# A change to a kernel

A Trainium2 kernel in raw Bass for eight cores. Each change is traced through the code before it is run; then its result is given, and at the end why.

## The inputs

The reference program's inputs, by name, type and shape, before any split over the cores:

~~~text
x: float32 [8, 128, 256]
ctx_2048: float32 [8, 128, 256]
mask_1xSxS2_ff0: float32 [1, 128, 128]
L0_xattn_Wq: float32 [256, 2048]
L0_xattn_bq: float32 [2048]
L0_xattn_Wk: float32 [256, 512]
L0_xattn_bk: float32 [512]
L0_xattn_Wv: float32 [256, 512]
L0_xattn_bv: float32 [512]
L0_xattn_Wo: float32 [2048, 256]
L0_xattn_qn_w: float32 [128]
L0_xattn_kn_w: float32 [128]
L0_ffn_gate_weight: float32 [32, 256]
L0_ffn_gate_up_proj: float32 [32, 192, 256]
L0_ffn_down_proj: float32 [32, 256, 96]
L1_xattn_wq: float32 [256, 256]
L1_xattn_bq: float32 [256]
L1_xattn_wkv: float32 [512, 256]
L1_xattn_bkv: float32 [512]
L1_xattn_wp: float32 [256, 256]
L1_xattn_bp: float32 [256]
L1_ffn_gate_w: float32 [1024, 256]
L1_ffn_gate_b: float32 [1024]
L1_ffn_val_w: float32 [1024, 256]
L1_ffn_val_b: float32 [1024]
L1_ffn_out_w: float32 [256, 1024]
L1_ffn_out_b: float32 [256]
~~~

## The kernel

This version passes the check below. Parts that the changes do not touch are left out, as marked.

~~~python
from contextlib import ExitStack
import concourse.bass as bass
from concourse import mybir
P = 128
BANK = 512
F32 = mybir.dt.float32
F32R = mybir.dt.float32r
BF16 = mybir.dt.bfloat16
ALU = mybir.AluOpType
ACT = mybir.ActivationFunctionType
AX_X = mybir.AxisListType.X
CORES = 8
B, S, D = 8, 128, 256
KC = D // P
NH0, NKV0, HD0 = 16, 4, 128
GH = NH0 // NKV0
NE, TOPK, INTER = 32, 8, 96
THRESHOLD = 0.8
EG = 4
NG = NE // EG
GW = EG * INTER
GT = GW // P
NH1 = 16
HD1 = D // NH1
HC = P // HD1
HB = 4
VW = HD1 + 1
LAST1 = D - HB * HD1
HIDDEN = 4 * D
HALF = HIDDEN // 2
QUARTER = HIDDEN // 4
POOLS = 208
QUADRANT = 32
HP = QUADRANT // HD1
HT = HIDDEN // P
RND = 12582912.0
LN_EPS, RMS_EPS = 1e-5, 1e-6
WGU = 2 * KC * GW
WDN = GT * D
WM = WGU + WDN
LEAD = 4
SPLIT_DOWN = (1, 3, 4, 5, 6)
WHOLE_DOWN = tuple(g for g in range(NG) if g not in SPLIT_DOWN)
POOL_DOWN = 5
VECTOR_DOWN = tuple(g for g in SPLIT_DOWN if g != POOL_DOWN)
WARM_START, WARM_KEYS, WARM_QUERY, WARM_MAXIMA, WARM_NORM, WARM_PROBS, WARM_LAST, WARM_OUT, WARM_HIDDEN = 11, 1, 12, 6, 15, 2, 1, 6, 15
BQ0, BV0, QN, KN, BQ1, BK1 = (slice(a, a + n) for a, n in ((0, NH0), (16, NKV0), (20, 1), (21, 1), (22, KC), (24, KC)))
COLS = 26
BV1, BP, BG, BVAL, BO = (slice(a, a + n) for a, n in (
    (0, D), (D, D), (2 * D, HIDDEN), (2 * D + HIDDEN, HIDDEN), (2 * D + 2 * HIDDEN, D)))
ROWS = 3 * D + 2 * HIDDEN
K_MADE, K_SQ, K_SUMS, K_NORM, K_SCALED, K_TURNED, K_KEPT = range(1, 8)
SIGNALS = """
x_in ctx_in cols_in mask_in bk_in wk_in wv_in gate_in wkv1_in wqp_in bias1_in wf_in0 wf_in1 wf_in2 out_stored
ident ones bk_zeroed head_mask powers key_scale
vpe1 rstd1 xn1 x1_turned x1_kept vpe2 rstd2 xn2 x2_turned x2_kept vpe3 rstd3 vpe4 rstd4
keys0 v_made v_kept
q_made q_kept q_sq ssq q_eps q_norm scores scores_read maxima exps sums_inverted probs p_turned p_kept pv o_kept y0 x1_added
logits r_max ex comb x_hi x_lo wgu_hi wgu_lo0 wgu_lo1 wdn_hi wdn_lo wdn_lo_pool
gate_up silu gu weighed h_turned h_hi h_split h_kept down
k1_made k1_kept v1_made v1_kept v1_ready pair_mask keys1
wqp_scale wqp_ready wqp_turned wqp_kept wp_split units_zeroed
wsum gamma_made gamma_ready wf_raw wf_clipped wf_ready
x3_scale x3_ready x3_turned x3_kept q1_made q1_kept0 q1_kept1 s1 s1_max s1_exp p1_turned p1_kept0 p1_kept1
pv1 o1_made o1_by_127 o_ready o_turned o1_kept out1 x2_biased x3_added
x4_ready x4_turned x4_kept mm_gate mm_val gate_b_split val_biased gate_silu
h_inv h_ready0 h_ready1 hid_pool hid_dve hid_by_127 hid_turned hid_kept0 hid_kept1 ffn_out x3_biased done
chain
""".split()
def build(nc, io, out):
    with ExitStack() as ctx:
        room = ctx
        def sb(name, shape, dt=F32):
            return room.enter_context(nc.sbuf_tensor(name, shape, dt))
        psum = ctx.enter_context(nc.psum_tensor("psum", [P, 8 * BANK], F32))
        bank = [psum[:, i * BANK:(i + 1) * BANK] for i in range(8)]
        s = {n: ctx.enter_context(nc.semaphore(n)) for n in SIGNALS}
        wq_in = [ctx.enter_context(nc.semaphore(f"wq_in{g}")) for g in range(NKV0)]
        wo_in = [ctx.enter_context(nc.semaphore(f"wo_in{g}")) for g in range(NKV0)]
        wm_in = [ctx.enter_context(nc.semaphore(f"wm_in{g}")) for g in range(NG)]
        x = sb("x", [P, D])
        ctx_t = sb("ctx_t", [P, KC, S])
        cols = sb("cols", [P, COLS])
        mask = sb("mask", [P, S])
        gate_t = sb("gate_t", [P, KC, NE])
        wkv1 = sb("wkv1", [P, KC, 2 * D])
        wqp = sb("wqp", [P, 2 * KC, D])
        wm = sb("wm", [P, NG, WM])
        wf = sb("wf", [P, 3, KC * HIDDEN])
        bias1 = sb("bias1", [P, ROWS])
        ident = sb("ident", [P, P])
        ones = sb("ones", [P, P])
        pos_half = sb("pos_half", [P, 1])
        neg_half = sb("neg_half", [P, 4])
        head_mask = sb("head_mask", [P, HC])
        key_scale = sb("key_scale", [P, 1])
        pair_mask = sb("pair_mask", [P, HP])
        seen = sb("seen", [P, 2])
        wsum = sb("wsum", [P, 3])
        w_amax = sb("w_amax", [P, 2 * KC])
        w_scale = sb("w_scale", [P, 2 * KC])
        w_inv = sb("w_inv", [P, 2 * KC])
# ... lines 103 to 173 left out
        silu = sb("silu", [P, 2, GW])
        gu = sb("gu", [P, 3, GW])
        h0 = sb("h0", [P, 2, GW])
        h0_t = sb("h0_t", [P, 2, GW])
# ... lines 178 to 214 left out
        SA, SB, TURN, QA, QB, PT, OT, ACC = 0, 7, 2, 4, 5, 6, 3, 1
# ... lines 216 to 221 left out
        H_BANK = (0, 4, 5, 3)
        turned_quarter = lambda i: by_head(bank[H_BANK[i]][:, 0:QUARTER], QUARTER // P)
        turned_place = lambda i: hid_t[:, i * HT // 4:(i + 1) * HT // 4, :]
        LATE = 6
        block = ctx.enter_context(nc.Block())
        def wait_kept(engine, g):
            if g in SPLIT_DOWN:
                engine.wait_ge(s["h_split"], SPLIT_DOWN.index(g) + 1)
            else:
                engine.wait_ge(s["h_kept"], WHOLE_DOWN.index(g) + 1)
        def turned_bank(g):
            return bank[0] if g >= LEAD and g % 2 == 0 else bank[TURN]
        def down_place(g):
            if g < LEAD:
                return wdh[:, :], wdl[:, :]
            i, half = divmod(g - LEAD, 2)
            at = slice(half * WDN, (half + 1) * WDN)
            return wgh[:, i, at], wgl[:, i, at]
# ... lines 240 to 243 left out
        def _(sp):
# ... lines 245 to 258 left out
            for j in range(3):
                sp.dma_start(wf[:, j, :], io[("gate_w", "val_w", "out_w")[j]]).then_inc(s[f"wf_in{j}"], 16)
            for g in range(NG):
                sp.dma_start(wm[:, g, :], io["wm"][g]).then_inc(wm_in[g], 16)
            sp.dma_start(bias1[:, :], io["bias1"].partition_broadcast(P)).then_inc(s["bias1_in"], 16)
# ... lines 264 to 267 left out
        def _(pe):
            def turn(to, src, n, signal):
                for c in range(n):
                    last = nc.tensor.transpose(to[:, c * P:(c + 1) * P], src[:, c * P:(c + 1) * P], ident[:, :])
                last.then_inc(s[signal], 1)
            def keep_clock(n, to):
                for _ in range(n):
                    nc.tensor.matmul(to[:, 0:P], ones[:, :], ones[:, :], start=True, stop=True)
# ... lines 276 to 299 left out
            def values():
                pe.wait_ge(s["wv_in"], 16)
                for c in range(KC):
                    last = nc.tensor.matmul(bank[ACC], ctx_t[:, c, :], wkv0[:, 1, c, :], start=c == 0, stop=c == KC - 1)
                last.then_inc(s["v_made"], 1)
            def turn_keys():
                pe.wait_ge(s["keys0"], K_SCALED)
                turn(bank[PT], k_scaled, NKV0, "keys0")
            def sums_of_squares(g):
                pe.wait_ge(s["q_sq"], g + 1)
                if g >= 1:
                    pe.wait_ge(s["q_eps"], g)
                for r in range(GH):
                    h = g * GH + r
                    last = nc.tensor.matmul(bank[TURN][:, D + h:D + h + 1], q_sq[:, g % 2, r * S:(r + 1) * S], ones[:, 0:1],
                                            start=True, stop=True)
                last.then_inc(s["ssq"], 1)
# ... lines 317 to 326 left out
            def turn_probs(g):
                pe.wait_ge(s["probs"], g + 1)
                if g >= 1:
                    pe.wait_ge(s["p_kept"], g)
                turn(bank[PT], probn[:, g % 2], GH, "p_turned")
            def attend(g):
                pe.wait_ge(s["p_kept"], g + 1)
                if g == 0:
                    pe.wait_ge(s["v_kept"], 1)
                if g >= 1:
                    pe.wait_ge(s["o_kept"], g)
                nc.tensor.matmul(bank[OT], v[:, g * HD0:(g + 1) * HD0], p_t[:, g % 2], start=True, stop=True).then_inc(s["pv"], 1)
            def out_projection(g, first, end):
                pe.wait_ge(s["o_kept"], g + 1)
                pe.wait_ge(wo_in[g], 16)
                for r in range(first, end):
                    h = g * GH + r
                    last = nc.tensor.matmul(bank[ACC][:, 0:D], o_t[:, g % 2, r * S:(r + 1) * S], wo[:, h, :],
                                            start=h == 0, stop=h == NH0 - 1)
                if end == GH:
                    last.then_inc(s["y0"], 1)
            def keys1():
                pe.wait_ge(s["wkv1_in"], 16)
                pe.wait_ge(s["q_kept"], NKV0)
                for j in range(KC):
                    for c in range(KC):
                        last = nc.tensor.matmul(bank[QA][:, j * S:(j + 1) * S], wkv1[:, c, j * P:(j + 1) * P], ctx_t[:, c, :],
                                                start=c == 0, stop=c == KC - 1)
                last.then_inc(s["k1_made"], 1)
            def values1():
                for c in range(KC):
                    last = nc.tensor.matmul(bank[QB][:, 0:D], ctx_t[:, c, :], wkv1[:, c, D:2 * D], start=c == 0, stop=c == KC - 1)
                last.then_inc(s["v1_made"], 1)
# ... lines 360 to 388 left out
            def weight_sizes():
                pe.wait_ge(s["wsum"], 3)
                pe.wait_ge(s["scores_read"], NKV0)
                nc.tensor.matmul(bank[SB][:, 0:3], ones[:, :], wsum[:, :], start=True, stop=True).then_inc(s["gamma_made"], 1)
            pe.wait_ge(s["wqp_ready"], 1)
            pe.wait_ge(s["p_kept"], NKV0)
            for j in range(2):
                for r in range(KC):
                    for c in range(KC):
                        last = nc.tensor.transpose(bank[(SA, PT)[j]][:, c * D + r * P:c * D + (r + 1) * P],
                                                   wqp[:, j * KC + r, c * P:(c + 1) * P], ident[:, :])
                last.then_inc(s["wqp_turned"], 1)
            pe.wait_ge(s["xn2"], 1)
            pe.wait_ge(s["q_eps"], NKV0)
            turn(bank[TURN], xn, KC, "x2_turned")
            weight_sizes()
            pe.wait_ge(s["x1_added"], 1)
            nc.tensor.matmul(bank[ACC][:, 0:D], ident[:, :], x1[:, :], start=True, stop=False)
            pe.wait_ge(s["x2_kept"], 1)
            pe.wait_ge(s["gate_in"], 16)
            for c in range(KC):
                last = nc.tensor.matmul(bank[TURN][:, D:D + NE], xn_t[:, 1, c, :], gate_t[:, c, :], start=c == 0, stop=c == KC - 1)
            last.then_inc(s["logits"], 1)
            def gate_up(g):
                pe.wait_ge(wm_in[g], 16)
                if g == 0:
                    pe.wait_ge(s["o_kept"], NKV0)
                    pe.wait_ge(s["k1_kept"], 1)
                if g == 1:
                    pe.wait_ge(s["v1_kept"], 1)
                    pe.wait_ge(s["wqp_kept"], 2)
                if g == 2:
                    pe.wait_ge(s["gamma_ready"], 1)
                if g >= 3:
                    pe.wait_ge(s["gu"], g - 2)
                if g >= LEAD:
                    pe.wait_ge(s["x_lo"], 1)
                    pe.wait_ge(s["wgu_lo0"], g - LEAD + 1)
                    pe.wait_ge(s["wgu_lo1"], g - LEAD + 1)
                    for half in range(2):
                        for c in range(KC):
                            at = slice((half * KC + c) * GW, (half * KC + c + 1) * GW)
                            high, low = wgh[:, g % 2, at], wgl[:, g % 2, at]
                            to = gu_bank[g % 3][half][:, 0:GW]
                            nc.tensor.matmul(to, xh[:, c, :], high, start=c == 0, stop=False)
                            nc.tensor.matmul(to, xh[:, c, :], low, start=False, stop=False)
                            last = nc.tensor.matmul(to, xl[:, c, :], high, start=False, stop=c == KC - 1)
                    last.then_inc(s["gate_up"], 1)
                    return
                for half in range(2):
                    for c in range(KC):
                        at = (half * KC + c) * GW
                        last = nc.tensor.matmul(gu_bank[g % 3][half][:, 0:GW], xn_t[:, 1, c, :], wm[:, g, at:at + GW],
                                                start=c == 0, stop=c == KC - 1)
                last.then_inc(s["gate_up"], 1)
            def turn_hidden(g):
                pe.wait_ge(s["weighed"], g + 1)
                if g == 0:
                    pe.wait_ge(s["r_max"], 1)
                    pe.wait_ge(s["ex"], 1)
                if 1 <= g < LEAD:
                    wait_kept(pe, g - 1)
                if g > LEAD:
                    wait_kept(pe, g - 2)
                turn(turned_bank(g), h0[:, g % 2], GT, "h_turned")
            def down(g):
                wait_kept(pe, g)
                to = bank[ACC][:, 0:D]
                if g not in SPLIT_DOWN:
                    for t in range(GT):
                        at = WGU + t * D
                        last = nc.tensor.matmul(to, h0_t[:, g % 2, t * P:(t + 1) * P], wm[:, g, at:at + D],
                                                start=False, stop=g == NG - 1 and t == GT - 1)
                else:
                    if g == POOL_DOWN:
                        pe.wait_ge(s["wdn_lo_pool"], 1)
                    else:
                        pe.wait_ge(s["wdn_lo"], VECTOR_DOWN.index(g) + 1)
                    place = down_place(g)
                    for t in range(GT):
                        high, low = (w[:, t * D:(t + 1) * D] for w in place)
                        h_high, h_low = (h[:, g % 2, t * P:(t + 1) * P] for h in (hh, hl))
                        nc.tensor.matmul(to, h_high, high, start=False, stop=False)
                        nc.tensor.matmul(to, h_high, low, start=False, stop=False)
                        last = nc.tensor.matmul(to, h_low, high, start=False, stop=g == NG - 1 and t == GT - 1)
                last.then_inc(s["down"], 1)
            for g in range(LEAD):
                gate_up(g)
            for g in range(LEAD):
                turn_hidden(g)
                if g == LEAD - 1:
                    pe.wait_ge(s["gu"], LEAD + 2)
                    turn_hidden(LEAD)
                gate_up(g + LEAD)
                down(g)
            for g in range(LEAD, NG):
                if g + 1 < NG:
                    turn_hidden(g + 1)
                down(g)
            keep_clock(WARM_QUERY, bank[5])
            pe.wait_ge(s["x3_ready"], 1)
            turn(bank[TURN], x_dq, KC, "x3_turned")
            pe.wait_ge(s["x3_kept"], 1)
            pe.wait_ge(s["wqp_kept"], 2)
            for j in range(KC):
                for c in range(KC):
                    last = nc.tensor.matmul(q1_bank[j][:, 0:S], wqp_t[:, 0, c, j * P:(j + 1) * P], x3_t[:, c, :],
                                            start=c == 0, stop=c == KC - 1)
                last.then_inc(s["q1_made"], 1)
            def scores1(c):
                pe.wait_ge(s[f"q1_kept{c}"], 1)
                pe.wait_ge(s["keys1"], c + 1)
                for j in range(4):
                    rows = slice(j * QUADRANT, (j + 1) * QUADRANT)
                    last = nc.tensor.matmul(s1_bank[j][:, c * HP * S:(c + 1) * HP * S], q1_t[rows, c, :], kd[rows, c, :, :],
                                            start=True, stop=True)
                    if c == KC - 1:
                        last.then_inc(s["s1"], 1)
            def turn_probs1(j):
                pe.wait_ge(s["s1_exp"], j + 1)
                if j >= 2:
                    pe.wait_ge(s[f"p1_kept{j % 2}"], j // 2)
                for r in range(HB):
                    last = nc.tensor.transpose(p1_bank[j % 2][:, r * S:(r + 1) * S], prob1[:, j * HB + r, :], ident[:, :])
                last.then_inc(s["p1_turned"], 1)
            def attend1(j):
                pe.wait_ge(s[f"p1_kept{j % 2}"], j // 2 + 1)
                if j == 0:
                    pe.wait_ge(s["v1_ready"], 1)
                    pe.wait_ge(s["x2_biased"], 1)
                for r in range(HB):
                    h = j * HB + r
                    to = bank[ACC][:, h * VW:(h + 1) * VW] if j < 3 else bank[LATE][:, r * VW:(r + 1) * VW]
                    last = nc.tensor.matmul(to, p1_t[:, j, r * S:(r + 1) * S],
                                            v1b[:, h, :], start=True, stop=True)
                last.then_inc(s["pv1"], 1)
            for c in range(KC):
                scores1(c)
            keep_clock(WARM_MAXIMA, bank[TURN])
            turn_probs1(0)
            keep_clock(WARM_PROBS, bank[TURN])
            turn_probs1(1)
            attend1(0)
            turn_probs1(2)
            attend1(1)
            turn_probs1(3)
            attend1(2)
            keep_clock(WARM_LAST, bank[TURN])
            attend1(3)
            keep_clock(WARM_OUT, bank[5])
            pe.wait_ge(s["o_ready"], 1)
            turn(bank[TURN], whole, KC, "o_turned")
            pe.wait_ge(s["o1_kept"], 1)
            pe.wait_ge(s["wp_split"], 2)
            for part in (wp_hi, wp_lo):
                for c in range(KC):
# ... lines 545 to 579 left out
        def _(dve):
            steps = [0]
            def chained(ins):
                steps[0] += 1
                ins.then_inc(s["chain"], 1)
                dve.wait_ge(s["chain"], steps[0])
            def moments(n, src):
                i = n - 1
                chained(nc.vector.bn_stats(stats[:, i, :], src))
                chained(nc.vector.bn_aggr(mv[:, i, :], stats[:, i, :]))
            def variance(n):
                i = n - 1
                nc.vector.tensor_scalar(vpe[:, i:i + 1], mv[:, i, 1:2], LN_EPS, None, ALU.add).then_inc(s[f"vpe{n}"], 1)
            def normed(n, src):
                i = n - 1
                dve.wait_ge(s[f"rstd{n}"], 1)
                return nc.vector.tensor_scalar(xn[:, :], src[:, :], mv[:, i, 0:1], rstd[:, i:i + 1], ALU.subtract, ALU.mult)
# ... lines 597 to 624 left out
            def key_sums():
                dve.wait_ge(s["keys0"], K_SQ)
                chained(nc.vector.tensor_reduce(k_sum[:, 0, :], by_head(k_sq[:, :], NKV0), AX_X, ALU.add))
                nc.vector.tensor_scalar(k_sum[:, 1, :], k_sum[:, 0, :], HD0 * RMS_EPS, None, ALU.add).then_inc(s["keys0"], 1)
            def scale_keys():
                dve.wait_ge(s["keys0"], K_NORM)
                nc.vector.tensor_tensor(by_head(k_scaled[:, :], NKV0), by_head(bank[SA], NKV0), spread(k_norm[:, :], HD0),
                                        ALU.mult).then_inc(s["keys0"], 1)
            def keep_queries(g):
                dve.wait_ge(s["q_made"], g + 1)
                nc.vector.tensor_tensor(by_head(q_t[:, g, :], GH), by_head(q_bank[g % 2], GH),
                                        spread(cols[:, g * GH:(g + 1) * GH], S), ALU.add).then_inc(s["q_kept"], 1)
            def query_sums(g):
                dve.wait_ge(s["ssq"], g + 1)
                nc.vector.tensor_scalar(q_eps[:, heads(g)], bank[TURN][:, D + g * GH:D + (g + 1) * GH], HD0 * RMS_EPS, None,
                                        ALU.add).then_inc(s["q_eps"], 1)
# ... lines 641 to 652 left out
            def largest_scores(g):
                dve.wait_ge(s["scores_read"], g + 1)
                nc.vector.tensor_reduce(nmax[:, heads(g)], by_head(sc[:, g % 2], GH), AX_X, ALU.max, negate=True
                                        ).then_inc(s["maxima"], 1)
            def invert_sums(g):
                dve.wait_ge(s["exps"], g + 1)
                nc.vector.reciprocal(rinv[:, heads(g)], rsum[:, heads(g)]).then_inc(s["sums_inverted"], 1)
            def scales_of_wqp():
                dve.wait_ge(s["wqp_in"], 16)
                for j in range(2):
                    last = nc.vector.tensor_reduce(w_amax[:, j * KC:(j + 1) * KC], wqp[:, j * KC:(j + 1) * KC, :], AX_X, ALU.max,
                                                   apply_absolute_value=True)
                chained(last)
                chained(nc.vector.tensor_scalar(w_scale[:, :], w_amax[:, :], 1.0 / 127.0, 1e-8, ALU.mult, ALU.max))
                nc.vector.reciprocal(w_inv[:, :], w_scale[:, :]).then_inc(s["wqp_scale"], 1)
            def dequantised_wqp():
                dve.wait_ge(s["wqp_scale"], 1)
                for r in range(2 * KC):
                    last = nc.vector.tensor_scalar(wqp[:, r, :], wqp[:, r, :], w_inv[:, r:r + 1], RND, ALU.mult, ALU.add)
                chained(last)
                for r in range(2 * KC):
                    last = nc.vector.tensor_scalar(wqp[:, r, :], wqp[:, r, :], RND, w_scale[:, r:r + 1], ALU.subtract, ALU.mult)
                last.then_inc(s["wqp_ready"], 1)
            def keep_out(g):
                dve.wait_ge(s["pv"], g + 1)
                if g >= 2:
                    dve.wait_ge(s["y0"], g - 1)
                nc.vector.tensor_scalar(o_t[:, g % 2], bank[OT], cols[:, BV0][:, g:g + 1], None, ALU.add).then_inc(s["o_kept"], 1)
# ... lines 681 to 714 left out
            def gammas():
                dve.wait_ge(s["gamma_made"], 1)
                chained(nc.vector.tensor_scalar(gamma[:, :], bank[SB][:, 0:3], 1.0 / (D * HIDDEN), 1e-5, ALU.mult, ALU.max))
                nc.vector.reciprocal(ginv[:, :], gamma[:, :]).then_inc(s["gamma_ready"], 1)
            def low_x():
                dve.wait_ge(s["x_hi"], 1)
                nc.vector.tensor_tensor(xl[:, :, :], xn_t[:, 1], xh[:, :, :].bitcast(F32), ALU.subtract).then_inc(s["x_lo"], 1)
            gammas()
            nc.vector.memset(r_prob[:, NE:], -1.0)
            dve.wait_ge(s["logits"], 1)
            dve.wait_ge(s["rstd2"], 1)
            chained(nc.vector.tensor_reduce(r_max[:, :], bank[TURN][:, D:D + NE], AX_X, ALU.max, negate=True))
            nc.vector.tensor_tensor(r_max[:, :], r_max[:, :], rstd[:, 1:2], ALU.mult).then_inc(s["r_max"], 1)
            dve.wait_ge(s["ex"], 1)
            chained(nc.vector.reciprocal(r_inv[:, :], r_sum[:, :]))
            chained(nc.vector.tensor_scalar(r_prob[:, 0:NE], r_ex[:, :], r_inv[:, 0:1], None, ALU.mult))
            chained(nc.vector.max(top[:, :], r_prob[:, 0:NE]))
            chained(nc.vector.tensor_reduce(tsum[:, 0:1], top[:, :], AX_X, ALU.add))
            chained(nc.vector.tensor_scalar(tsum[:, 0:1], tsum[:, 0:1], 1e-12, None, ALU.max))
            chained(nc.vector.reciprocal(tinv[:, 0:1], tsum[:, 0:1]))
            chained(nc.vector.tensor_scalar(share[:, :], top[:, :], tinv[:, 0:1], None, ALU.mult))
            chained(nc.vector.tensor_tensor_scan(cum[:, :], share[:, :], share[:, :], 0.0, ALU.add, ALU.bypass))
            nc.vector.tensor_copy(kept[:, 0:1], top[:, 0:1])
            nc.vector.tensor_copy(find[:, 0:1], top[:, 0:1])
            nc.vector.tensor_scalar(left[:, 1:], cum[:, 0:TOPK - 1], THRESHOLD, 1.0, ALU.is_lt, ALU.subtract)
            chained(nc.vector.scalar_tensor_tensor(kept[:, 1:], cum[:, 0:TOPK - 1], THRESHOLD, top[:, 1:], ALU.is_lt, ALU.mult))
            nc.vector.tensor_tensor(find[:, 1:], kept[:, 1:], left[:, 1:], ALU.add)
            chained(nc.vector.tensor_reduce(tsum[:, 1:2], kept[:, :], AX_X, ALU.add))
            chained(nc.vector.tensor_scalar(tsum[:, 1:2], tsum[:, 1:2], 1e-12, None, ALU.max))
            chained(nc.vector.reciprocal(tinv[:, 1:2], tsum[:, 1:2]))
            nc.vector.tensor_tensor(tinv[:, 1:2], tinv[:, 1:2], rstd[:, 1:2], ALU.mult)
            chained(nc.vector.match_replace(rest[:, :], find[:, :], r_prob[:, :], -2.0))
            chained(nc.vector.tensor_tensor(sel[:, :], rest[:, 0:NE], r_prob[:, 0:NE], ALU.not_equal))
            nc.vector.scalar_tensor_tensor(comb[:, :], sel[:, :], tinv[:, 1:2], r_prob[:, 0:NE], ALU.mult, ALU.mult
                                           ).then_inc(s["comb"], 1)
            def gate_times_up(g):
                dve.wait_ge(s["silu"], g + 1)
                if g >= 3:
                    dve.wait_ge(s["weighed"], g - 2)
                nc.vector.tensor_tensor(gu[:, g % 3, :], silu[:, g % 2, :], gu_bank[g % 3][1][:, 0:GW], ALU.mult).then_inc(s["gu"], 1)
            def clipped_wf(j):
                dve.wait_ge(s["wf_raw"], j + 1)
                nc.vector.tensor_scalar(wf[:, j, :], wf[:, j, :], RND + 1.0, RND - 1.0, ALU.min, ALU.max).then_inc(s["wf_clipped"], 1)
            def ternary_wf(j):
                dve.wait_ge(s["wf_clipped"], j + 1)
                nc.vector.tensor_scalar(w_ffn[:, j, :], wf[:, j, :], RND, None, ALU.subtract).then_inc(s["wf_ready"], 1)
            def low_gate_up(g):
                dve.wait_ge(s["wgu_hi"], 2 * (g - LEAD) + 2)
                at = slice(WGU // 2, WGU)
                nc.vector.tensor_tensor(wgl[:, g % 2, at], wm[:, g, at], wgh[:, g % 2, at].bitcast(F32), ALU.subtract
                                        ).then_inc(s["wgu_lo1"], 1)
            def low_down(g):
                dve.wait_ge(s["wdn_hi"], SPLIT_DOWN.index(g) + 1)
                high, low = down_place(g)
                nc.vector.tensor_tensor(low, wm[:, g, WGU:], high.bitcast(F32), ALU.subtract).then_inc(s["wdn_lo"], 1)
            def low_hidden(g):
                dve.wait_ge(s["h_hi"], SPLIT_DOWN.index(g) + 1)
                nc.vector.tensor_tensor(hl[:, g % 2, :], turned_bank(g)[:, 0:GW], hh[:, g % 2, :].bitcast(F32), ALU.subtract
                                        ).then_inc(s["h_split"], 1)
            gate_times_up(0)
            low_x()
            clipped_wf(0)
            gate_times_up(1)
            ternary_wf(0)
            low_gate_up(LEAD)
            gate_times_up(2)
            low_gate_up(LEAD + 1)
            gate_times_up(3)
            low_down(1)
            gate_times_up(4)
            low_hidden(1)
            low_gate_up(LEAD + 2)
            clipped_wf(1)
            gate_times_up(5)
            low_gate_up(LEAD + 3)
            gate_times_up(6)
            low_down(3)
            low_hidden(3)
            low_hidden(4)
            low_down(4)
            gate_times_up(7)
            low_hidden(5)
            low_down(6)
            low_hidden(6)
            ternary_wf(1)
            dve.wait_ge(s["down"], NG)
            x2 = bank[ACC][:, 0:D]
            chained(normed_and_quantised(3, x2, 0, 1e-8))
            dve.wait_ge(s["x3_scale"], 1)
            nc.vector.tensor_scalar(x_dq[:, :], whole[:, :], RND, scale[:, 0:1], ALU.subtract, ALU.mult).then_inc(s["x3_ready"], 1)
            nc.vector.tensor_tensor(x2b[:, :], x2, bias1[:, BP], ALU.add).then_inc(s["x2_biased"], 1)
            clipped_wf(2)
            dve.wait_ge(s["q1_made"], 2)
            nc.vector.tensor_scalar(q1_t[:, 1, :], q1_bank[1][:, 0:S], cols[:, BQ1][:, 1:2], None, ALU.add).then_inc(s["q1_kept1"], 1)
            def largest1(j):
                dve.wait_ge(s["s1"], j + 1)
                nc.vector.tensor_reduce(nmax1[:, j * HB:(j + 1) * HB], by_head(s1_bank[j], HB), AX_X, ALU.max, negate=True
                                        ).then_inc(s["s1_max"], 1)
            def keep_probs1(j):
                dve.wait_ge(s["p1_turned"], j + 1)
                nc.vector.tensor_copy(p1_t[:, j, :], p1_bank[j % 2]).then_inc(s[f"p1_kept{j % 2}"], 1)
            def weighted_values(h, n, sums):
                part = sums[:, 0:n * VW].rearrange("p (h d) -> p h d", h=n)
                chained(nc.vector.reciprocal(rinv1[:, h:h + n], part[:, :, HD1]))
                nc.vector.tensor_tensor(by_head(o1[:, h * HD1:(h + n) * HD1], n), part[:, :, 0:HD1], spread(rinv1[:, h:h + n], HD1),
                                        ALU.mult).then_inc(s["o1_made"], 1)
            largest1(0)
            largest1(1)
            largest1(2)
            keep_probs1(0)
            largest1(3)
            keep_probs1(1)
            chained(nc.vector.memset(o1[:, D + 1:], 127.0 * 1e-8))
            keep_probs1(3)
            dve.wait_ge(s["pv1"], 3)
            weighted_values(0, NH1 - HB, bank[ACC])
            dve.wait_ge(s["o1_made"], 1)
            chained(nc.vector.tensor_reduce(o1[:, D:D + 1], o1[:, 0:LAST1], AX_X, ALU.max, apply_absolute_value=True))
            dve.wait_ge(s["pv1"], 4)
            weighted_values(NH1 - HB, HB, bank[LATE])
            dve.wait_ge(s["o1_made"], 2)
            chained(nc.vector.tensor_reduce(amax[:, 1:2], o1[:, LAST1:], AX_X, ALU.max, apply_absolute_value=True))
            chained(nc.vector.reciprocal(inv[:, 1:2], amax[:, 1:2]))
            dve.wait_ge(s["o1_by_127"], 2)
            nc.vector.tensor_scalar(whole[:, :], o1_127[:, :], inv[:, 1:2], RND, ALU.mult, ALU.add).then_inc(s["o_ready"], 1)
            scaled = nc.vector.tensor_scalar(scale[:, 1:2], amax[:, 1:2], 1.0 / 127.0, None, ALU.mult)
            ternary_wf(2)
            chained(scaled)
            dve.wait_ge(s["out1"], 1)
            nc.vector.scalar_tensor_tensor(x3[:, :], bank[0][:, 0:D], scale[:, 1:2], x2b[:, :], ALU.mult, ALU.add
                                           ).then_inc(s["x3_added"], 1)
            dve.wait_ge(s["x3_added"], 1)
            normed_and_quantised(4, x3[:, :], 2, 1e-5 / 127.0).then_inc(s["x4_ready"], 1)
            dve.wait_ge(s["rstd4"], 2)
            for j in range(2):
                last = nc.vector.scalar_tensor_tensor(unit[:, j:j + 1], amax[:, 2:3], rstd[:, 3:4], gamma[:, j:j + 1], ALU.mult, ALU.mult)
            chained(last)
            chained(nc.vector.reciprocal(inv_unit[:, :], unit[:, 0:1]))
            dve.wait_ge(s["units_zeroed"], 1)
            chained(nc.vector.tensor_copy(unit_hi[:, :], inv_unit[:, :]))
# ... lines 855 to 864 left out
            def hidden(half):
                dve.wait_ge(s["gate_silu"], half + 1)
                dve.wait_ge(s["val_biased"], half + 1)
                at = slice(half * HALF + POOLS, (half + 1) * HALF)
                nc.vector.tensor_tensor(hid[:, at], gate_s[:, at], val[:, at], ALU.mult).then_inc(s["hid_dve"], 1)
# ... lines 870 to 892 left out
        def _(act):
# ... lines 894 to 898 left out
            def keep_x(n):
                act.wait_ge(s[f"x{n}_turned"], 1)
                nc.scalar.activation(xn_t[:, n - 1], by_head(bank[TURN][:, 0:D], KC), ACT.Copy).then_inc(s[f"x{n}_kept"], 1)
            def keep_keys():
                act.wait_ge(s["keys0"], K_TURNED)
                act.wait_ge(s["key_scale"], 1)
                nc.scalar.activation(k_t[:, :], bank[PT], ACT.Copy, scale=key_scale[:, 0:1]).then_inc(s["keys0"], 1)
            def squares(g):
                act.wait_ge(s["q_kept"], g + 1)
                if g >= 2:
                    act.wait_ge(s["ssq"], g - 1)
                nc.scalar.activation(q_sq[:, g % 2], q_t[:, g], ACT.Square).then_inc(s["q_sq"], 1)
            def exps(g):
                act.wait_ge(s["maxima"], g + 1)
                if g >= 2:
                    act.wait_ge(s["probs"], g - 1)
                for r in range(GH):
                    h = g * GH + r
                    last = nc.scalar.activation(prob[:, g % 2, r * S:(r + 1) * S], sc[:, g % 2, r * S:(r + 1) * S], ACT.Exp,
                                                bias=nmax[:, h:h + 1], accum_out=rsum[:, h:h + 1])
                last.then_inc(s["exps"], 1)
            def keep_probs(g):
                act.wait_ge(s["p_turned"], g + 1)
                if g >= 2:
                    act.wait_ge(s["pv"], g - 1)
                nc.scalar.activation(p_t[:, g % 2], bank[PT], ACT.Copy).then_inc(s["p_kept"], 1)
            def keep_out(g):
                act.wait_ge(s["pv"], g + 1)
                if g >= 2:
                    act.wait_ge(s["y0"], g - 1)
                nc.scalar.activation(o_t[:, g % 2], bank[OT], ACT.Identity, bias=cols[:, BV0][:, g:g + 1]).then_inc(s["o_kept"], 1)
# ... lines 930 to 947 left out
            keep_probs(2)
            keep_probs(3)
            def sizes(j):
                act.wait_ge(s[f"wf_in{j}"], 16)
                act.wait_ge(s["q_made"], NKV0)
                if j == 2:
                    act.wait_ge(s["wsum"], 1)
                own = wq[:, j % 2 * KC:(j % 2 + 1) * KC]
                nc.scalar.activation(own, wf[:, j, :].rearrange("p (g c n) -> p g c n", g=KC, c=KC), ACT.Abs,
                                     accum_out=wsum[:, j:j + 1]).then_inc(s["wsum"], 1)
            act.wait_ge(s["k1_made"], 1)
            for c in range(KC):
                last = nc.scalar.activation(k1_t[:, c, :], bank[QA][:, c * S:(c + 1) * S], ACT.Identity, bias=cols[:, BK1][:, c:c + 1])
            last.then_inc(s["k1_kept"], 1)
            for j in range(3):
                sizes(j)
            act.wait_ge(s["v1_made"], 1)
            nc.scalar.activation(v1[:, :], bank[QB][:, 0:D], ACT.Copy).then_inc(s["v1_kept"], 1)
            keep_x(2)
            act.wait_ge(s["x2_kept"], 1)
            nc.scalar.activation(xh[:, :, :], xn_t[:, 1], ACT.Copy).then_inc(s["x_hi"], 1)
            for j in range(2):
                act.wait_ge(s["wqp_turned"], j + 1)
                nc.scalar.activation(wqp_t[:, j], by_head(bank[(SA, PT)[j]], KC), ACT.Copy).then_inc(s["wqp_kept"], 1)
            act.wait_ge(s["r_max"], 1)
            nc.scalar.activation(r_ex[:, :], bank[TURN][:, D:D + NE], ACT.Exp, bias=r_max[:, 0:1], scale=rstd[:, 1:2], accum_out=r_sum[:, 0:1]
                                 ).then_inc(s["ex"], 1)
            def silus(g):
                act.wait_ge(s["gate_up"], g + 1)
                if g >= 2:
                    act.wait_ge(s["gu"], g - 1)
                nc.scalar.activation(silu[:, g % 2, :], gu_bank[g % 3][0][:, 0:GW], ACT.Silu, scale=rstd[:, 1:2]).then_inc(s["silu"], 1)
            def keep_hidden(g):
                act.wait_ge(s["h_turned"], g + 1)
                if g >= 2:
                    act.wait_ge(s["down"], g - 1)
                if g not in SPLIT_DOWN:
                    nc.scalar.activation(h0_t[:, g % 2, :], turned_bank(g)[:, 0:GW], ACT.Copy).then_inc(s["h_kept"], 1)
                else:
                    nc.scalar.activation(hh[:, g % 2, :], turned_bank(g)[:, 0:GW], ACT.Copy).then_inc(s["h_hi"], 1)
            def high_gate_up(g, half):
                act.wait_ge(wm_in[g], 16)
                if g >= LEAD + 2:
                    act.wait_ge(s["gate_up"], g - 1)
                at = slice(half * WGU // 2, (half + 1) * WGU // 2)
                nc.scalar.activation(wgh[:, g % 2, at], wm[:, g, at], ACT.Copy).then_inc(s["wgu_hi"], 1)
            def high_down(g):
                act.wait_ge(wm_in[g], 16)
                if g == SPLIT_DOWN[1]:
                    act.wait_ge(s["down"], SPLIT_DOWN[0] + 1)
                if g >= LEAD:
                    act.wait_ge(s["gate_up"], LEAD + 3 + (g - LEAD) // 2)
                nc.scalar.activation(down_place(g)[0], wm[:, g, WGU:], ACT.Copy).then_inc(s["wdn_hi"], 1)
            def raw_wf(j):
                act.wait_ge(s["gamma_ready"], 1)
                nc.scalar.activation(wf[:, j, :], wf[:, j, :], ACT.Copy, bias=RND, scale=ginv[:, j:j + 1]).then_inc(s["wf_raw"], 1)
            raw_wf(0)
            silus(0)
            raw_wf(1)
            silus(1)
            high_gate_up(LEAD, 0)
            high_gate_up(LEAD, 1)
            silus(2)
            high_gate_up(LEAD + 1, 0)
            high_gate_up(LEAD + 1, 1)
            keep_hidden(0)
            silus(3)
            high_down(1)
            silus(4)
            high_gate_up(LEAD + 2, 0)
            high_gate_up(LEAD + 2, 1)
            keep_hidden(1)
            silus(5)
            keep_hidden(2)
            high_gate_up(LEAD + 3, 0)
            high_gate_up(LEAD + 3, 1)
            silus(6)
            high_down(3)
            keep_hidden(3)
            keep_hidden(4)
            high_down(4)
            high_down(5)
            silus(7)
            keep_hidden(5)
            high_down(6)
            keep_hidden(6)
            keep_hidden(7)
            raw_wf(2)
            nc.scalar.activation(seen[:, 0:1], ident[:, 0:1], ACT.Exp)
            act.wait_ge(s["down"], NG)
            act.wait_ge(s["bias1_in"], 16)
            nc.scalar.activation(gate_b[:, :], bias1[0:3 * QUADRANT, BG], ACT.Copy).then_inc(s["gate_b_split"], 1)
            nc.scalar.activation(wp_hi[:, :, :], wqp_t[:, 1], ACT.Copy).then_inc(s["wp_split"], 1)
            act.wait_ge(s["x3_turned"], 1)
            nc.scalar.activation(x3_t[:, :, :], by_head(bank[TURN][:, 0:D], KC), ACT.Copy).then_inc(s["x3_kept"], 1)
            act.wait_ge(s["q1_made"], 1)
            nc.scalar.activation(q1_t[:, 0, :], q1_bank[0][:, 0:S], ACT.Identity, bias=cols[:, BQ1][:, 0:1]).then_inc(s["q1_kept0"], 1)
            def exps1(j):
                act.wait_ge(s["s1_max"], j + 1)
                for r in range(HB):
                    h = j * HB + r
                    last = nc.scalar.activation(prob1[:, h, :], s1_bank[j][:, r * S:(r + 1) * S], ACT.Exp, bias=nmax1[:, h:h + 1])
                last.then_inc(s["s1_exp"], 1)
            for j in range(4):
                exps1(j)
            act.wait_ge(s["p1_turned"], 3)
            nc.scalar.activation(p1_t[:, 2, :], p1_bank[0], ACT.Copy).then_inc(s["p1_kept0"], 1)
            for n, at in ((1, slice(0, LAST1)), (2, slice(LAST1, D))):
                act.wait_ge(s["o1_made"], n)
                nc.scalar.activation(o1_127[:, at], o1[:, at], ACT.Copy, scale=127.0).then_inc(s["o1_by_127"], 1)
            act.wait_ge(s["o_turned"], 1)
            nc.scalar.activation(o1_t[:, :, :], by_head(bank[TURN][:, 0:D], KC), ACT.Copy, bias=-RND).then_inc(s["o1_kept"], 1)
            nc.scalar.activation(seen[:, 1:2], ident[:, 0:1], ACT.Silu)
            act.wait_ge(s["x4_turned"], 1)
            nc.scalar.activation(x4_t[:, :, :], by_head(bank[TURN][:, 0:D], KC), ACT.Copy, bias=-RND).then_inc(s["x4_kept"], 1)
            act.wait_ge(s["x4_turned"], 2)
            nc.scalar.activation(units_t[:, :], bank[TURN][0:3 * QUADRANT, 0:P], ACT.Copy).then_inc(s["x4_kept"], 1)
            for half in range(2):
                act.wait_ge(s["mm_gate"], half + 1)
                nc.scalar.activation(gate_s[:, half * HALF:(half + 1) * HALF], s1_bank[half], ACT.Silu, scale=unit[:, 0:1]
                                     ).then_inc(s["gate_silu"], 1)
            for half in range(2):
                at = slice(half * HALF, (half + 1) * HALF)
                act.wait_ge(s["hid_dve"], half + 1)
                act.wait_ge(s["hid_pool"], half + 1)
                nc.scalar.activation(hid_127[:, at], hid[:, at], ACT.Copy, scale=127.0).then_inc(s["hid_by_127"], 1)
            act.wait_ge(s["h_inv"], 1)
            act.wait_ge(s["hid_by_127"], 2)
            nc.scalar.activation(hid_rnd[:, 3 * QUARTER:], hid_127[:, 3 * QUARTER:], ACT.Copy, bias=RND, scale=inv[:, 3:4]
                                 ).then_inc(s["h_ready1"], 1)
            for i, quarter in ((0, 0), (2, 1)):
                act.wait_ge(s["hid_turned"], i + 1)
                nc.scalar.activation(turned_place(quarter), turned_quarter(quarter), ACT.Copy, bias=-RND).then_inc(s["hid_kept1"], 1)
        @block.gpsimd
        def _(pool):
            nc.gpsimd.memset(ident[:, :], 0.0).then_inc(s["ident"], 1)
            nc.gpsimd.memset(pos_half[:, :], 0.5).then_inc(s["powers"], 1)
            nc.gpsimd.memset(neg_half[:, :], -0.5).then_inc(s["powers"], 1)
            pool.wait_ge(s["ident"], 1)
            nc.gpsimd.affine_select(out=ident[:, :], in_=ident[:, :], compare_op=ALU.not_equal, fill=1.0,
                                    base=0, pattern=[[-1, P]], channel_multiplier=1).then_inc(s["ident"], 1)
            def inverse_std(n, count=1):
                i = n - 1
                pool.wait_ge(s[f"vpe{n}"], count)
                nc.gpsimd.tensor_tensor(rstd[:, i:i + 1], vpe[:, i:i + 1], neg_half[:, 0:1], ALU.pow).then_inc(s[f"rstd{n}"], 1)
            pool.wait_ge(s["powers"], 2)
            inverse_std(1)
            nc.gpsimd.memset(head_mask[:, :], float(HD1) ** -0.5).then_inc(s["head_mask"], 1)
            pool.wait_ge(s["head_mask"], 1)
            nc.gpsimd.affine_select(out=head_mask[:, :], in_=head_mask[:, :], compare_op=ALU.is_ge, fill=0.0,
                                    base=0, pattern=[[-HD1, HC]], channel_multiplier=1).then_inc(s["head_mask"], 1)
            pool.wait_ge(s["head_mask"], 2)
            nc.gpsimd.affine_select(out=head_mask[:, :], in_=head_mask[:, :], compare_op=ALU.is_ge, fill=0.0,
                                    base=HD1 - 1, pattern=[[HD1, HC]], channel_multiplier=-1).then_inc(s["head_mask"], 1)
            def query_norms(g):
                pool.wait_ge(s["q_eps"], g + 1)
                nc.gpsimd.tensor_tensor(q_norm[:, heads(g)], q_eps[:, heads(g)], neg_half[:, :], ALU.pow).then_inc(s["q_norm"], 1)
            def normed_probs(g):
                pool.wait_ge(s["sums_inverted"], g + 1)
                if g >= 2:
                    pool.wait_ge(s["p_turned"], g - 1)
                nc.gpsimd.tensor_tensor(by_head(probn[:, g % 2], GH), by_head(prob[:, g % 2], GH), spread(rinv[:, heads(g)], S),
                                        ALU.mult).then_inc(s["probs"], 1)
            pool.wait_ge(s["keys0"], K_SUMS)
            nc.gpsimd.tensor_tensor(k_norm[:, :], k_sum[:, 1, :], neg_half[:, :], ALU.pow).then_inc(s["keys0"], 1)
            query_norms(0)
            query_norms(1)
            query_norms(2)
            normed_probs(0)
            query_norms(3)
            normed_probs(1)
            normed_probs(2)
            normed_probs(3)
            def spread_keys(c):
                keys = k1_t[:, c, :].rearrange("p (o e) -> p o e", o=1).broadcast_to([P, HP, S])
                nc.gpsimd.tensor_tensor(kd[:, c], keys, spread(pair_mask[:, :], S), ALU.mult).then_inc(s["keys1"], 1)
            pool.wait_ge(s["pair_mask"], 1)
            pool.wait_ge(s["k1_kept"], 1)
            for c in range(KC):
                spread_keys(c)
            inverse_std(2)
            def weigh(g):
                pool.wait_ge(s["gu"], g + 1)
                if g == 0:
                    pool.wait_ge(s["comb"], 1)
                if g >= 2:
                    pool.wait_ge(s["h_turned"], g - 1)
                nc.gpsimd.tensor_tensor(by_head(h0[:, g % 2, :], EG), by_head(gu[:, g % 3, :], EG),
                                        spread(comb[:, g * EG:(g + 1) * EG], INTER), ALU.mult).then_inc(s["weighed"], 1)
            def low_gate_up(g):
                pool.wait_ge(s["wgu_hi"], 2 * (g - LEAD) + 1)
                at = slice(0, WGU // 2)
                nc.gpsimd.tensor_tensor(wgl[:, g % 2, at], wm[:, g, at], wgh[:, g % 2, at].bitcast(F32), ALU.subtract
                                        ).then_inc(s["wgu_lo0"], 1)
            def low_down(g):
                pool.wait_ge(s["wdn_hi"], SPLIT_DOWN.index(g) + 1)
                high, low = down_place(g)
                nc.gpsimd.tensor_tensor(low, wm[:, g, WGU:], high.bitcast(F32), ALU.subtract).then_inc(s["wdn_lo_pool"], 1)
            weigh(0)
            nc.gpsimd.memset(v1b[:, :, HD1:VW], 1.0)
            weigh(1)
            low_gate_up(LEAD)
            low_gate_up(LEAD + 1)
            weigh(2)
            low_gate_up(LEAD + 2)
            weigh(3)
            weigh(4)
            low_gate_up(LEAD + 3)
            weigh(5)
            weigh(6)
            low_down(POOL_DOWN)
            weigh(7)
            nc.gpsimd.memset(units[:, :], 0.0).then_inc(s["units_zeroed"], 1)
            pool.wait_ge(s["bias1_in"], 16)
            pool.wait_ge(s["v1_kept"], 1)
            nc.gpsimd.tensor_tensor(v1b[:, :, 0:HD1], by_head(v1[:, :], NH1), by_head(bias1[:, BV1], NH1), ALU.add).then_inc(s["v1_ready"], 1)
            def floor_and_inverse_std(n, i):
                pool.wait_ge(s[f"vpe{n}"], 1)
                nc.gpsimd.tensor_tensor(low[:, i:i + 1], low[:, i:i + 1], pos_half[:, :], ALU.pow).then_inc(s[f"rstd{n}"], 1)
                inverse_std(n, 2)
            floor_and_inverse_std(3, 0)
            pool.wait_ge(s["x3_ready"], 1)
            pool.wait_ge(s["wp_split"], 1)
            nc.gpsimd.tensor_tensor(wp_lo[:, :, :], wqp_t[:, 1], wp_hi[:, :, :].bitcast(F32), ALU.subtract).then_inc(s["wp_split"], 1)
            pool.wait_ge(s["wp_split"], 2)
            pool.wait_ge(s["gate_b_split"], 1)
            low_row = gate_b[QUADRANT:QUADRANT + 1, :]
            nc.gpsimd.tensor_tensor(low_row, bias1[QUADRANT:QUADRANT + 1, BG], low_row.bitcast(F32), ALU.subtract
                                    ).then_inc(s["gate_b_split"], 1)
            pool.wait_ge(s["gate_b_split"], 2)
            floor_and_inverse_std(4, 2)
            nc.gpsimd.tensor_tensor(x3b[:, :], x3[:, :], bias1[:, BO], ALU.add).then_inc(s["x3_biased"], 1)
            for half in range(2):
                pool.wait_ge(s["gate_silu"], half + 1)
                pool.wait_ge(s["val_biased"], half + 1)
                at = slice(half * HALF, half * HALF + POOLS)
                nc.gpsimd.tensor_tensor(hid[:, at], gate_s[:, at], val[:, at], ALU.mult).then_inc(s["hid_pool"], 1)
def lay_out(i):
    import numpy as np
    a = {n: np.asarray(w) for n, w in i.items()}
    def chunked(w):
        return w.reshape(-1, P, w.shape[1]).transpose(1, 0, 2)
    wq = chunked(a["L0_xattn_Wq"]).reshape(P, KC, NKV0, GH * HD0).transpose(2, 0, 1, 3)
    c, p = np.divmod(np.arange(D), P)
    own = (HB * (p // QUADRANT) + HP * c + p % QUADRANT // HD1) * HD1 + p % HD1
    wkv1 = np.concatenate([a["L1_xattn_wkv"][:D][own], a["L1_xattn_wkv"][D:]])
    cols = np.concatenate([
        a["L0_xattn_bq"].reshape(NH0, HD0).T, a["L0_xattn_bv"].reshape(NKV0, HD0).T,
        a["L0_xattn_qn_w"][:, None], a["L0_xattn_kn_w"][:, None],
        a["L1_xattn_bq"][own].reshape(KC, P).T, a["L1_xattn_bkv"][:D][own].reshape(KC, P).T], axis=1)
    gu = a["L0_ffn_gate_up_proj"]
    inner = [w.reshape(NG, GW, KC, P).transpose(0, 3, 2, 1).reshape(NG, P, KC * GW) for w in (gu[:, :INTER], gu[:, INTER:])]
    down = a["L0_ffn_down_proj"].transpose(0, 2, 1).reshape(NG, GT, P, D).transpose(0, 2, 1, 3).reshape(NG, P, GT * D)
    shared = {
        "wk0": chunked(a["L0_xattn_Wk"]), "wv0": chunked(a["L0_xattn_Wv"]), "wq": wq, "wo": chunked(a["L0_xattn_Wo"]),
        "bk": a["L0_xattn_bk"][None], "cols": cols, "mask": a["mask_1xSxS2_ff0"][0],
        "gate_t": chunked(a["L0_ffn_gate_weight"].T), "wm": np.concatenate([*inner, down], axis=2),
        "wkv1": chunked(wkv1.T),
        "wqp": np.concatenate([w.reshape(KC, P, D) for w in (a["L1_xattn_wq"][own], a["L1_xattn_wp"])]).transpose(1, 0, 2),
        "gate_w": chunked(a["L1_ffn_gate_w"].T).reshape(P, -1), "val_w": chunked(a["L1_ffn_val_w"].T).reshape(P, -1),
        "out_w": chunked(a["L1_ffn_out_w"].T).reshape(P, -1),
        "bias1": np.concatenate([a["L1_xattn_bkv"][D:], a["L1_xattn_bp"], a["L1_ffn_gate_b"], a["L1_ffn_val_b"], a["L1_ffn_out_b"]]),
    }
    shared = {f"in_{n}": np.ascontiguousarray(w) for n, w in shared.items()}
    return [{**shared, "in_x": np.ascontiguousarray(a["x"][b]), "in_ctx_t": np.ascontiguousarray(chunked(a["ctx_2048"][b].T))}
            for b in range(CORES)]
def kernel(**inputs):
    import numpy as np
    import concourse.bacc as bacc
    from concourse.bass_utils import run_bass_kernel_spmd
    nc = bacc.Bacc("TRN2", target_bir_lowering=False, num_devices=CORES)
    maps = lay_out(inputs)
    io = {n[3:]: nc.dram_tensor(n, w.shape, mybir.dt.from_np(w.dtype), kind="ExternalInput").ap() for n, w in maps[0].items()}
    out = nc.dram_tensor("out", (S, D), F32, kind="ExternalOutput").ap()
    build(nc, io, out)
    r = run_bass_kernel_spmd(nc, maps, core_ids=list(range(CORES)))
    return np.stack([r.results[b]["out"] for b in range(CORES)])
~~~

## The check

Each version is built for the chip and then run in the instruction-level simulator with its race detector on. The run must end, and the outputs must be finite and agree with the reference within bounds. A version can fail by a data race, a semaphore race, a deadlock, NaN or inf, wrong values, a read of memory that it has not written, or a refusal by the build. The simulator fills memory that was never written with NaN and refuses most reads of bytes that still belong to an earlier tile. The race detector takes semaphore waits and drains, with what follows from them, as order. Queue order serves between TensorE's matmuls and transposes, except in the row-tile case below; on another engine it does not order a compute instruction's write after an earlier compute instruction's read, whatever the distance. It also counts as data races, when nothing orders them, two engines on one PSUM bank and 32-partition quadrant, reads included; two matmuls from different row tiles of one tiling mode into one bank and quadrant; and two Pool instructions in which different Q7 cores both read or both write the same 16 partitions, the cores being counted from each operand's start partition. A wait on an engine's compute instruction covers its earlier compute instructions. Most reads of SBUF or PSUM bytes last written under another tensor's name are refused, padding included.

## Change 1, to the kernel above

~~~diff
--- before.py
+++ after.py
@@ -39,6 +39,7 @@
 WDN = GT * D
 WM = WGU + WDN
 LEAD = 4
+AHEAD = 3
 SPLIT_DOWN = (1, 3, 4, 5, 6)
 WHOLE_DOWN = tuple(g for g in range(NG) if g not in SPLIT_DOWN)
 POOL_DOWN = 5
@@ -446,6 +447,8 @@
                 if g == 0:
                     pe.wait_ge(s["r_max"], 1)
                     pe.wait_ge(s["ex"], 1)
+                if g == LEAD:
+                    pe.wait_ge(s["gu"], LEAD + 2)
                 if 1 <= g < LEAD:
                     wait_kept(pe, g - 1)
                 if g > LEAD:
@@ -472,16 +475,15 @@
                         nc.tensor.matmul(to, h_high, low, start=False, stop=False)
                         last = nc.tensor.matmul(to, h_low, high, start=False, stop=g == NG - 1 and t == GT - 1)
                 last.then_inc(s["down"], 1)
-            for g in range(LEAD):
+            for g in range(AHEAD):
                 gate_up(g)
-            for g in range(LEAD):
+            for g in range(NG - AHEAD):
                 turn_hidden(g)
-                if g == LEAD - 1:
-                    pe.wait_ge(s["gu"], LEAD + 2)
-                    turn_hidden(LEAD)
-                gate_up(g + LEAD)
+                gate_up(g + AHEAD)
+                if g == LEAD:
+                    turn_hidden(LEAD + 1)
                 down(g)
-            for g in range(LEAD, NG):
+            for g in range(NG - AHEAD, NG):
                 if g + 1 < NG:
                     turn_hidden(g + 1)
                 down(g)
@@ -776,22 +778,22 @@
             clipped_wf(0)
             gate_times_up(1)
             ternary_wf(0)
+            gate_times_up(2)
+            low_down(1)
             low_gate_up(LEAD)
-            gate_times_up(2)
+            gate_times_up(3)
+            low_hidden(1)
             low_gate_up(LEAD + 1)
-            gate_times_up(3)
-            low_down(1)
             gate_times_up(4)
-            low_hidden(1)
+            clipped_wf(1)
             low_gate_up(LEAD + 2)
-            clipped_wf(1)
             gate_times_up(5)
+            low_down(3)
+            low_hidden(3)
             low_gate_up(LEAD + 3)
             gate_times_up(6)
-            low_down(3)
-            low_hidden(3)
+            low_down(4)
             low_hidden(4)
-            low_down(4)
             gate_times_up(7)
             low_hidden(5)
             low_down(6)
@@ -1005,27 +1007,27 @@
             silus(0)
             raw_wf(1)
             silus(1)
+            silus(2)
+            keep_hidden(0)
+            high_down(1)
             high_gate_up(LEAD, 0)
             high_gate_up(LEAD, 1)
-            silus(2)
+            silus(3)
+            keep_hidden(1)
             high_gate_up(LEAD + 1, 0)
             high_gate_up(LEAD + 1, 1)
-            keep_hidden(0)
-            silus(3)
-            high_down(1)
             silus(4)
+            keep_hidden(2)
             high_gate_up(LEAD + 2, 0)
             high_gate_up(LEAD + 2, 1)
-            keep_hidden(1)
             silus(5)
-            keep_hidden(2)
+            high_down(3)
+            keep_hidden(3)
             high_gate_up(LEAD + 3, 0)
             high_gate_up(LEAD + 3, 1)
             silus(6)
-            high_down(3)
-            keep_hidden(3)
+            high_down(4)
             keep_hidden(4)
-            high_down(4)
             high_down(5)
             silus(7)
             keep_hidden(5)
@@ -1146,14 +1148,14 @@
             weigh(0)
             nc.gpsimd.memset(v1b[:, :, HD1:VW], 1.0)
             weigh(1)
+            weigh(2)
             low_gate_up(LEAD)
+            weigh(3)
             low_gate_up(LEAD + 1)
-            weigh(2)
+            weigh(4)
             low_gate_up(LEAD + 2)
-            weigh(3)
-            weigh(4)
+            weigh(5)
             low_gate_up(LEAD + 3)
-            weigh(5)
             weigh(6)
             low_down(POOL_DOWN)
             weigh(7)
~~~

### Trace

1. The hunks in order.
 - Constant `AHEAD = 3` is new.
 - `turn_hidden` takes in the wait `gu >= LEAD + 2`, for g == 4 only.
 - The TensorE loops: three leading `gate_up` calls instead of four, a main loop over `range(5)`, a tail over `range(5, 8)`. Banks touched: `gu_bank[g % 3]`, TURN (2), bank 0, ACC (1).
 - VectorE: new order of `gate_times_up`, `low_gate_up`, `low_down`, `low_hidden`, `clipped_wf(1)`. Semaphores `gu`, `wgu_lo1`, `wdn_lo`, `h_split`, `wf_clipped`.
 - ScalarE: new order of `silus`, `keep_hidden`, `high_down`, `high_gate_up`. Semaphores `silu`, `h_kept`, `h_hi`, `wdn_hi`, `wgu_hi`.
 - Pool: new order of `weigh` and `low_gate_up`. Semaphores `weighed`, `wgu_lo0`.
 No buffer or shape changes.

2. The new queues, unrolled.
 - PE: G0 G1 G2 | T0 G3 D0 | T1 G4 D1 | T2 G5 D2 | T3 G6 D3 | T4 G7 T5 D4 | T6 D5 | T7 D6 | D7. Each of G, T, D appears eight times in rising order, so `gate_up`, `h_turned` and `down` still count by g.
 - ACT: silu0, silu1, silu2, keep0, hd1, hgu4, silu3, keep1, hgu5, silu4, keep2, hgu6, silu5, hd3, keep3, hgu7, silu6, hd4, keep4, hd5, silu7, keep5, hd6, keep6, keep7.
 - DVE: m0, low_x, m1, m2, ld1, lg4, m3, lh1, lg5, m4, lg6, m5, ld3, lh3, lg7, m6, ld4, lh4, m7, lh5, ld6, lh6.
 - Pool: w0, w1, w2, lg4, w3, lg5, w4, lg6, w5, lg7, w6, ld5, w7.

3. Does every index-based count still match? `wdn_hi` and `h_hi` follow 1,3,4,5,6, which is `SPLIT_DOWN`. `h_split` follows 1,3,4,5,6. `wdn_lo` follows 1,3,4,6, which is `VECTOR_DOWN`. `h_kept` follows 0,2,7, which is `WHOLE_DOWN`. `wgu_hi` rises by two for 4,5,6,7. Each semaphore keeps one incrementing engine. No wait can be met by the wrong increment.

4. Deadlock, first trips. G0 to G2 need only earlier work (`gamma_ready` is before m0 on DVE). silu0, m0, silu1, m1 follow. silu2 needs `gate_up >= 3` and `gu >= 1`, both met; m2 gives gu 3. w0 needs `comb`, incremented before m0. T0 then runs; G3 needs gu 1. keep0 needs `h_turned >= 1`, so D0 has `h_kept` 1. w1 and w2 need gu 3 and `h_turned` 1. hd1 and hgu4 wait only for `wm_in`. ld1 and both halves lg4 follow.
 T1 needs weighed 2 and `h_kept` 1. G4 needs gu 2, x_lo, and both lows at 1: present. D1 needs `h_split >= 1` from lh1, which stands behind m3. m3 needs silu3, which needs G3, already issued before D1. keep1 needs T1. No cycle.

5. Middle trips. lg5 on Pool is behind w3, which needs gu 4 and `h_turned >= 2` (T1): met before G5. hgu5 has no `gate_up` wait, since 5 < `LEAD + 2`. T2 needs weighed 3. D2 needs keep2, behind silu4 (G4 done). hgu6 needs `gate_up >= 5`, that is G4. T3 needs weighed 4 and keep2. G6 needs Pool lg6 behind w4: gu 5 comes from m4, and m4 needs silu4 and weighed 2. hd3 needs `down >= 2`: D1 is done. D3 needs lh3, behind m5 and ld3; m5 needs silu5, whose G5 is done. Closed.

6. Last trips. T4 waits for weighed 5 and gu 6; m5 needs nothing from T4. hgu7 needs `gate_up >= 6` (G5). G7 needs Pool lg7 behind w5, which has gu 6 and `h_turned >= 4` (T3). hd4 and hd5 need `gate_up >= 7` (G6), issued before T4. keep4 needs T4 and down 3. T5 needs weighed 6 and `h_split >= 2`. D4 needs lh4, behind m6, whose silu6 needs G6. silu7 needs G7. T6 needs w6: gu 7 and `h_turned >= 5`. hd6 needs `gate_up >= 8`. w7 needs gu 8 and `h_turned >= 6`, both available; keep6 needs D4. T7 needs `h_split >= 4`; D5, D6 and D7 follow. The queue runs out, so the deadlock question closes.

7. Is the gate/up PSUM still guarded with only three groups ahead? G3 writes `gu_bank[0]` behind gu 1, and m0 itself waited for silu0. G4, G5, G6 and G7 wait for gu 2, 3, 4 and 5. Every reader of the third-previous group is covered by `s["gu"], g - 2`.

8. Bank 0 holds T4 and T6. `gu_bank` is defined in lines left out; T4's wait for gu 6 and G7 directly after it are the same relative order as before. With gu 6, groups 3, 4 and 5 are read. G6 was issued before T4 in both versions, G7 after it in both, so the order of bank 0's users is unchanged. T6 waits for `wait_kept(pe, 4)`, after both ScalarE and VectorE readers.

9. TURN bank. T0 waits for `r_max` and `ex`. T1 waits for keep0, T2 for lh1, T3 for keep2, T5 for lh3, T7 for lh5. In a split group the ScalarE read precedes VectorE's by `h_hi`. So no two engines meet in bank 2, even with keep0 and keep1 moved earlier. TensorE transposes and matmuls complete in program order by the Trainium skill's TensorE page, so the D chain in ACC keeps its order; no moved transpose writes bank 1, so its `has_written` bits are not cleared.

10. SBUF reuse. h0[g % 2]: w2 waits T0, w7 waits T5. gu[g % 3]: m3 waits w0, m7 waits w4. silu[g % 2]: silu2 waits m0. hh, hl and h0_t: keep3 waits D1, keep6 waits D4, and `low_hidden` follows through `h_hi`. None relies on queue order for write-after-read.

11. wgh and wgl. hgu6 overwrites slot 0 behind G4, and G4 itself waited for both lg4 halves, so those readers are done too. hgu7 likewise behind G5. The Pool and VectorE writes of wgl slot 0 follow `wgu_hi`, hence G4. hd4 and hd5 overwrite slot 0 behind G6, hd6 slot 1 behind G7. ld4 and ld5 follow through `wdn_hi`. wdh and wdl for group 3 follow D1, which waited for ld1. Closed.

12. First writes moved earlier: could hd1 or ld1 now touch storage still used under another name? The allocations are left out. hd1 still stands behind keep0, hence T0, in ScalarE's queue; ld1 follows it through `wdn_hi`. By T0, attention's TensorE work is issued before and complete. No visible earlier user remains. hgu4 moves later than it was.

13. Pool neighbours: w2 writes h0 slot 0 and reads gu; lg4 reads wm and wgh, writes wgl, all from partition 0. Cores keep their own partitions, and no operand crosses them. Operands and engines stay as legal as their definitions, which are unaltered. The clock matmuls into `bank[5]` after D7 follow T7, whose weighed 8 implies gu 8.

14. Arithmetic is unchanged: same groups, same additions in ACC in rising g, final `stop` at g == 7. The riskiest new access is T4 into bank 0 inside the generic loop; it is closed by `pe.wait_ge(s["gu"], LEAD + 2)` in `turn_hidden`. The forecast is a pass, with the left-out allocation lines as the residual risk.

Verdict before the run: it passes the check (chance of passing: 93 in 100).

### Result

The version passed the check. It also gave the right result on a Trainium2 chip.

## Why change 1 passed

A near version deadlocked:

~~~text
DeadlockException: Deadlock detected!
simulate(): machine quiescent with 6 timeline(s) still parked — deadlock:
  Core 0: ACT waits for PE, PE waits for DVE, DVE waits for ACT.
  Core 0: ACT is stuck at I-1127 (EventSemaphore, just before kernel.py:978): gate_up (Sem168) is 4 and must be >= 5. PE I-361 (Matmult, kernel.py:435) would add 1, but comes 23 instructions after I-335, where PE is stuck; 3 more instructions would add to it.
[cut]
~~~

From that version to this one (the hunks that bear on the fault; 3 others are left out):

~~~diff
--- before.py
+++ after.py
@@ -473,13 +476,13 @@
                         last = nc.tensor.matmul(to, h_low, high, start=False, stop=g == NG - 1 and t == GT - 1)
                 last.then_inc(s["down"], 1)
-            for g in range(LEAD - 1):
+            for g in range(AHEAD):
                 gate_up(g)
-            for g in range(LEAD):
+            for g in range(NG - AHEAD):
                 turn_hidden(g)
+                gate_up(g + AHEAD)
+                if g == LEAD:
+                    turn_hidden(LEAD + 1)
                 down(g)
-                gate_up(g + LEAD - 1)
-            gate_up(NG - 1)
-            turn_hidden(LEAD)
-            for g in range(LEAD, NG):
+            for g in range(NG - AHEAD, NG):
                 if g + 1 < NG:
                     turn_hidden(g + 1)
@@ -776,20 +779,20 @@
             gate_times_up(1)
             ternary_wf(0)
+            gate_times_up(2)
+            low_down(1)
             low_gate_up(LEAD)
-            gate_times_up(2)
+            gate_times_up(3)
+            low_hidden(1)
             low_gate_up(LEAD + 1)
-            gate_times_up(3)
-            low_down(1)
             gate_times_up(4)
-            low_hidden(1)
+            clipped_wf(1)
             low_gate_up(LEAD + 2)
-            clipped_wf(1)
             gate_times_up(5)
+            low_down(3)
+            low_hidden(3)
             low_gate_up(LEAD + 3)
             gate_times_up(6)
-            low_down(3)
-            low_hidden(3)
+            low_down(4)
             low_hidden(4)
-            low_down(4)
             gate_times_up(7)
             low_hidden(5)
@@ -1005,25 +1008,25 @@
             raw_wf(1)
             silus(1)
+            silus(2)
+            keep_hidden(0)
+            high_down(1)
             high_gate_up(LEAD, 0)
             high_gate_up(LEAD, 1)
-            silus(2)
+            silus(3)
+            keep_hidden(1)
             high_gate_up(LEAD + 1, 0)
             high_gate_up(LEAD + 1, 1)
-            keep_hidden(0)
-            silus(3)
-            high_down(1)
             silus(4)
+            keep_hidden(2)
             high_gate_up(LEAD + 2, 0)
             high_gate_up(LEAD + 2, 1)
-            keep_hidden(1)
             silus(5)
-            keep_hidden(2)
+            high_down(3)
+            keep_hidden(3)
             high_gate_up(LEAD + 3, 0)
             high_gate_up(LEAD + 3, 1)
             silus(6)
-            high_down(3)
-            keep_hidden(3)
+            high_down(4)
             keep_hidden(4)
-            high_down(4)
             high_down(5)
             silus(7)
~~~

What `down(g)` waits for may stand behind a later group's `silus` or `gate_times_up` on ScalarE and VectorE only if TensorE issues that later group's `gate_up` before `down(g)`. The first place where the near version breaks this is group 1, a split group. `down(1)` waits for `h_split >= 1`, which `low_hidden(1)` gives after `keep_hidden(1)`.

In the near version TensorE ran `down(g)` before `gate_up(g + LEAD - 1)`, so `gate_up(4)` stood behind `down(1)`. ScalarE had `silus(4)` before `keep_hidden(1)`, and VectorE had `gate_times_up(4)` before `low_hidden(1)`. The message fits: `gate_up (Sem168) is 4 and must be >= 5` is the wait in `silus(4)`. PE waits for DVE at, likely, `down(1)`. DVE waits for ACT, likely in `gate_times_up(4)` for `silu >= 5`. This closes the cycle, by the printed code and in-order issue on each queue.

The passing version cuts it twice. `gate_up(g + AHEAD)` now precedes `down(g)`, so `gate_up(4)` is issued before `down(1)`. `keep_hidden(1)` now precedes `silus(4)`, and `low_hidden(1)` precedes `gate_times_up(4)`, so `h_split` reaches 1 without `gate_up(4)`. Either cut alone would break this particular cycle by the code. Later groups keep the same pattern: `gate_up(6)` precedes `down(3)`, and `low_hidden(3)` needs `gate_times_up(5)`, not `gate_up(6)`.

The trace in hindsight. The forecast was right. Step 4 decided it: it put `down(1)` behind `low_hidden(1)`, that behind `gate_times_up(3)` and `silus(3)`, and found `gate_up(3)` already issued. Steps 5 and 6 carried the same walk to the last group. Step 14 named the transpose into bank 0 as the riskiest access, whereas the near version's run shows the queue order to be the place that broke. Step 8 on `gu_bank` and step 12 on the moved first writes rested on left-out lines; the pass settles both for the simulator's check, and the separate chip run gave the right result.

To carry over. When a software pipeline's lead is shortened across several in-order queues, walk each group, split or whole, and confirm that what `down(g)` waits for does not stand behind work on a later group that TensorE issues only after `down(g)`.
